# A change to a kernel

A Trainium2 kernel in raw Bass. Each change is traced through the code before it is run; then its result is given, and at the end why.

## The inputs

From the reference program:

~~~python
kernel_name = 'mk_adj_ffn_d2_adj_r2_0356c4'
~~~

The reference program's inputs, by name, type and shape:

~~~text
x: float32 [32, 256, 128]
adj: float32 [32, 256, 256]
L0_gnn_epsilon: float32 []
L0_gnn_W1: float32 [128, 512]
L0_gnn_b1: float32 [512]
L0_gnn_rms_weight: float32 [512]
L0_gnn_W2: float32 [512, 128]
L0_gnn_b2: float32 [128]
L0_ffn_route_id: int32 [64]
L0_ffn_Wi: float32 [256, 128]
L0_ffn_bi: float32 [256]
L0_ffn_Wr: float32 [2, 16, 256, 256]
L0_ffn_br: float32 [2, 16, 256]
L0_ffn_Ws: float32 [2, 1, 256, 256]
L0_ffn_bs: float32 [2, 1, 256]
L0_ffn_Wo: float32 [128, 256]
L0_ffn_bo: float32 [128]
L1_gnn_fc_w: float32 [128, 1024]
L1_gnn_fc_b: float32 [1024]
L1_gnn_q_w: float32 [128, 1]
L1_gnn_q_b: float32 [1]
L1_gnn_k_w: float32 [128, 1]
L1_gnn_k_b: float32 [1]
L1_gnn_fp_w: float32 [1024, 128]
L1_gnn_fp_b: float32 [128]
L1_ffn_Wr: float32 [128, 8]
L1_ffn_W1s: float32 [128, 512]
L1_ffn_b1s: float32 [512]
L1_ffn_W2s: float32 [512, 128]
L1_ffn_b2s: float32 [128]
L1_ffn_W1p: float32 [8, 128, 512]
L1_ffn_b1p: float32 [8, 512]
L1_ffn_W2p: float32 [8, 512, 128]
L1_ffn_b2p: float32 [8, 128]
~~~

## The kernel

This version passes the check below. Parts that the changes do not touch are left out, as marked.

~~~python
from contextlib import ExitStack
import concourse.bass as bass
from concourse import mybir
F32 = mybir.dt.float32
BF16 = mybir.dt.bfloat16
I32 = mybir.dt.int32
ALU = mybir.AluOpType
ACT = mybir.ActivationFunctionType
AX = mybir.AxisListType
P = 128
GRAPHS = 32
TILES = 2
D = 128
NODES = P * TILES
LN_EPS = 1e-5
RMS_EPS = 1e-6
def pair(g):
    return g[0]
def par(g):
    return g[1]
# ... lines 21 to 24 left out
def count(g, each, k=None, back=0):
    n = each * (number(g) - back) + (each if k is None else k)
    return 0 if isinstance(n, int) and number(g) < back else n
def loads(g, back=0):
    return 16 * (pair(g) - back) + 16
def sweep(eng, depth, body, units=GRAPHS):
    first = (depth + 3) // 2 * 2
    def peeled(i):
        return lambda lag: graph(i - lag) if 0 <= i - lag < units else None
    for i in range(first):
        body(peeled(i))
    with eng.Fori(first // 2, units // 2) as j:
        for q in (0, 1):
            body(lambda lag: (j + (q - lag) // 2, (q - lag) % 2))
    for i in range(units, units + depth):
        body(peeled(i))
def one(ap):
    return ap.rearrange("p a d -> p (a d)")
def graph_rows(X, g):
    return one(X[:, bass.ds(pair(g), 1), par(g), :])
def transpose(nc, out, in_, ident):
    return nc.tensor.transpose(out, in_, ident)
def load_gnn0(eng, weights, weights_in, d):
    W1, W2, b1, rmsw, b2 = weights
# ... lines 49 to 63 left out
    router, W1, b1, W2, b2 = weights
# ... lines 65 to 67 left out
def gnn0(nc, outer, X, x_rest_in, ident, mhalf, lneps, rmseps, epsi, WC, WS, gnn0_weights, weights_in, ffn0_weights, ffn0_weights_in, d):
    with ExitStack() as ctx:
        def sb(name, shape, dt=F32):
            return ctx.enter_context(nc.sbuf_tensor(name, shape, dt))
        def two(name, shape, dt=F32):
            return [sb(name + "0", shape, dt), sb(name + "1", shape, dt)]
        def bank(name):
            return ctx.enter_context(nc.psum_tensor(name, [P, 512], F32))
        def sem(name):
            return outer.enter_context(nc.semaphore(name))
        W1, W2, b1, rmsw, b2 = gnn0_weights
        AT = two("a_AT", [P, TILES, NODES])
# ... lines 80 to 85 left out
        hb = two("a_hb", [P, TILES, 512])
# ... lines 87 to 91 left out
        hT = two("a_hT", [P, TILES, 4, P])
        tmp = two("a_tmp", [P, NODES])
        p_agg = bank("a_pagg")
        p_h = [bank("a_ph0"), bank("a_ph1")]
        p_t = [bank("a_pt0"), bank("a_pt1")]
# ... lines 97 to 107 left out
        hidden = sem("a_hidden")
        biased = sem("a_biased")
# ... lines 110 to 113 left out
        turned = sem("a_turned")
        turned_sb = sem("a_turned_sb")
        product = sem("a_product")
# ... lines 117 to 119 left out
        with nc.Block() as block:
# ... lines 121 to 221 left out
            def _(pe):
                pe.wait_ge(weights_in, 16 * 5)
                def body(at):
# ... lines 225 to 237 left out
                    if g := at(4):
                        for t in range(TILES):
                            pe.wait_ge(silu, count(g, 2, t + 1))
                            pe.wait_ge(turned_sb, count(g, 2, t + 1, back=1))
                            for f in range(4):
                                mm = transpose(nc, p_t[t][:, f * P:(f + 1) * P], hn[par(g)][:, t, f * P:(f + 1) * P], ident[:, :])
                            mm.then_inc(turned, 1)
                    if g := at(5):
                        pe.wait_ge(turned_sb, count(g, 2))
                        pe.wait_ge(added, count(g, 2, 1, back=1))
                        for t in range(TILES):
                            for f in range(4):
                                mm = nc.tensor.matmul(p_out[:, t * D:(t + 1) * D], hT[par(g)][:, t, f, :], W2[:, f, :],
# ... lines 251 to 254 left out
HID = 256
def ffn0(nc, outer, X, ident, mhalf, lneps, WC, biases, ids, weights, weights_in, gnn1_raw, gnn1_raw_in, d):
    with ExitStack() as ctx:
        def sb(name, shape, dt=F32):
            return ctx.enter_context(nc.sbuf_tensor(name, shape, dt))
        def two(name, shape, dt=F32):
            return [sb(name + "0", shape, dt), sb(name + "1", shape, dt)]
        def bank(name):
            return ctx.enter_context(nc.psum_tensor(name, [P, 512], F32))
        def sem(name):
            return outer.enter_context(nc.semaphore(name))
# ... lines 266 to 271 left out
        xT = two("b_xT", [P, NODES])
        hT = [two(f"b_hT{l}", [P, 2, NODES]) for l in range(3)]
# ... lines 274 to 276 left out
        p_h = bank("b_ph")
        p_y = [bank("b_py0"), bank("b_py1")]
        p_t = [bank("b_pt0"), bank("b_pt1")]
# ... lines 280 to 283 left out
        x_turned = sem("b_x_turned")
        x_sb = sem("b_x_sb")
# ... lines 286 to 288 left out
        turned = [sem(f"b_turned{l}") for l in range(2)]
        relu = [sem(f"b_relu{l}") for l in range(3)]
        product = sem("b_product")
        added = sem("b_added")
        with nc.Block() as block:
# ... lines 294 to 338 left out
            def _(act):
                act.wait_ge(weights_in, 64)
                def body(at):
# ... lines 342 to 345 left out
                    if g := at(3):
                        act.wait_ge(first, count(g, 1))
                        act.wait_ge(layer[0], count(g, 1, back=2))
                        for k in range(2):
                            act.activation(hT[0][par(g)][:, k, :], p_h[:, k * NODES:(k + 1) * NODES], ACT.Relu, bias=bi[:, k:k + 1]).then_inc(relu[0], 1)
                    for l in range(2):
                        if g := at(5 + 2 * l):
                            act.wait_ge(turned[l], count(g, 1))
                            act.wait_ge((product if l else layer[1]), count(g, 1, back=2))
                            for t in range(TILES):
                                e = act.value_load(ids[0:1, bass.ds(pair(g), 1), par(g) * 2 + t], min_val=0, max_val=EXPERTS0)
                                for k in range(2):
                                    act.activation(hT[l + 1][par(g)][:, k, t * P:(t + 1) * P],
                                                                  p_t[l][:, (2 * k + t) * P:(2 * k + t + 1) * P], ACT.Relu,
                                                                  bias=biases[:, bass.ds(e, 1), 2 * l + k]).then_inc(relu[l + 1], 1)
                sweep(act, 7, body)
            @block.tensor
            def _(pe):
                pe.wait_ge(weights_in, 64)
                def body(at):
                    if g := at(2):
                        pe.wait_ge(normed, count(g, 2))
                        pe.wait_ge(x_sb, count(g, 1, back=1))
                        for t in range(TILES):
                            mm = transpose(nc, p_x[:, t * P:(t + 1) * P], xln[par(g)][:, t, :], ident[:, :])
                        mm.then_inc(x_turned, 1)
                    if g := at(3):
                        pe.wait_ge(x_sb, count(g, 1))
                        pe.wait_ge(relu[0], count(g, 2, back=1))
                        for k in range(2):
                            mm = nc.tensor.matmul(p_h[:, k * NODES:(k + 1) * NODES], Wi[:, k * P:(k + 1) * P], xT[par(g)][:, :], start=True, stop=True)
                        mm.then_inc(first, 1)
                    for l in range(2):
                        if g := at(4 + 2 * l):
                            pe.wait_ge(relu[l], count(g, (4 if l else 2)))
                            pe.wait_ge(layer_sb[l], count(g, 1, back=1))
                            for t in range(TILES):
                                e = pe.value_load(ids[0:1, bass.ds(pair(g), 1), par(g) * 2 + t], min_val=0, max_val=EXPERTS0)
                                for k in range(2):
                                    mm = nc.tensor.matmul(p_y[l][:, t * HID:(t + 1) * HID], hT[l][par(g)][:, k, t * P:(t + 1) * P],
                                                          one(WC[:, l, bass.ds(e, 1), k * HID:(k + 1) * HID]), start=(k == 0), stop=(k == 1))
                            mm.then_inc(layer[l], 1)
                        if g := at(5 + 2 * l):
                            pe.wait_ge(layer_sb[l], count(g, 1))
                            pe.wait_ge(relu[l + 1], count(g, 4, back=1))
                            for t in range(TILES):
                                for k in range(2):
                                    mm = transpose(nc, p_t[l][:, (2 * k + t) * P:(2 * k + t + 1) * P], y[l][par(g)][:, t, k * P:(k + 1) * P], ident[:, :])
                            mm.then_inc(turned[l], 1)
                    if g := at(8):
                        pe.wait_ge(relu[2], count(g, 4))
                        pe.wait_ge(added, count(g, 2, 1, back=1))
                        for t in range(TILES):
                            for k in range(2):
                                mm = nc.tensor.matmul(p_out[:, t * D:(t + 1) * D], hT[2][par(g)][:, k, t * P:(t + 1) * P], Wo[:, k, :],
                                                      start=(k == 0), stop=(k == 1))
                        mm.then_inc(product, 1)
                sweep(pe, 8, body)
HEADS = 8
# ... lines 405 to 407 left out
def gnn1(nc, outer, X, ident, mhalf, lneps, raw, raw_in, route_weights, route_weights_in, d):
    with ExitStack() as ctx:
        def sb(name, shape, dt=F32):
            return ctx.enter_context(nc.sbuf_tensor(name, shape, dt))
        def two(name, shape, dt=F32):
            return [sb(name + "0", shape, dt), sb(name + "1", shape, dt)]
        def bank(name):
            return ctx.enter_context(nc.psum_tensor(name, [P, 512], F32))
        def sem(name):
            return outer.enter_context(nc.semaphore(name))
# ... lines 418 to 447 left out
        E = two("c_E", [P, TILES, HEADS, NODES])
# ... lines 449 to 451 left out
        ET = two("c_ET", [P, 512])
# ... lines 453 to 466 left out
        kept = sem("c_kept")
        x_turned = sem("c_x_turned")
        x_sb = sem("c_x_sb")
# ... lines 470 to 482 left out
        e_turned = sem("c_e_turned")
# ... lines 484 to 489 left out
        with nc.Block() as block:
            @block.sync
            def _(sp):
                load_route(sp, route_weights, route_weights_in, d)
                def body(at):
                    if g := at(0):
                        sp.wait_ge(masked, count(g, 1, back=2))
                        sp.dma_start(AN[par(g)][:, :, :], adj[bass.ds(pair(g), 1), par(g)].rearrange("a p t m -> (a p) t m")).then_inc(adj_in[par(g)], 16)
                sweep(sp, 0, body)
            @block.vector
            def _(dve):
                def body(at):
# ... lines 502 to 539 left out
                    if g := at(7):
                        dve.wait_ge(attended, count(g, 8))
                        dve.wait_ge(kept, count(g, 1))
# ... lines 543 to 549 left out
                    if g := g4:
                        dve.wait_ge(adj_in[par(g)], loads(g))
# ... lines 552 to 556 left out
                        dve.wait_ge(x_sb, count(g, 1))
# ... lines 558 to 565 left out
                    if g := at(1):
                        x = graph_rows(X, g)
                        dve.wait_ge(scale, count(g, 2))
                        dve.wait_ge(x_turned, count(g, 1, back=2))
                        dve.wait_ge(kept, count(g, 1, back=2))
# ... lines 571 to 606 left out
            def _(pool):
                def body(at):
# ... lines 609 to 625 left out
                    if g := at(1):
                        pool.wait_ge(normed, count(g, 2))
                        pool.tensor_tensor(graph_rows(residual, g), f[par(g)][:, :], out_c[:, :, :].rearrange("p t d -> p (t d)"), ALU.add).then_inc(kept, 1)
                sweep(pool, 6, body)
            @block.scalar
            def _(act):
                def body(at):
                    g5, g6 = at(5), at(6)
                    for w in range(8):
                        if g := g6:
                            act.wait_ge(e_turned, count(g, 8, w + 1))
# ... lines 637 to 640 left out
                            act.copy(ET[w % 2][:, :], p_e[w % 2][:, :]).then_inc(e_sb, 1)
                        if g := g5:
                            if w % 2 == 1:
# ... lines 644 to 646 left out
                                act.copy(V[par(g)][:, u // 2, (u % 2) * 512:(u % 2 + 1) * 512], p_v[:, :]).then_inc(values_sb, 1)
                            if w == 0:
                                act.wait_ge(shift_ready, count(g, 2))
                                act.wait_ge(leaky, count(g, 8))
                                act.wait_ge(e_turned, count(g, 8, back=2))
# ... lines 652 to 656 left out
                        if (g := at(2)) and w == 1:
                            act.wait_ge(x_turned, count(g, 1))
                            act.wait_ge(x_late, count(g, 1, back=2))
                            act.wait_ge(qk, count(g, 1, back=2))
                            act.copy(fT[par(g)][:, :], p_x[:, 0:NODES]).then_inc(x_sb, 1)
# ... lines 662 to 667 left out
            def _(pe):
                def body(at):
                    g4, g5, g6 = at(4), at(5), at(6)
                    def logits(h):
                        if g := g4:
# ... lines 673 to 676 left out
                            for t in range(TILES):
                                mm = nc.tensor.matmul(p_k[h % 2][:, t * NODES:(t + 1) * NODES], queriesT[par(g)][:, t * P:(t + 1) * P],
                                                      head_keys[par(g)][:, h, :], start=True, stop=True)
                            mm.then_inc(keys, 1)
# ... lines 681 to 688 left out
                    def turn(w):
                        if g := g6:
# ... lines 691 to 696 left out
                            for k in range(2):
                                for m in range(2):
                                    mm = transpose(nc, p_e[w % 2][:, (2 * k + m) * P:(2 * k + m + 1) * P], E[par(g)][:, t, 2 * u + k, m * P:(m + 1) * P], ident[:, :])
                            mm.then_inc(e_turned, 1)
                    def attend(w):
                        if g := g6:
# ... lines 703 to 707 left out
                            for k in range(2):
                                for m in range(2):
                                    mm = nc.tensor.matmul(p_out[:, t * D:(t + 1) * D], ET[w % 2][:, (2 * k + m) * P:(2 * k + m + 1) * P],
# ... lines 711 to 713 left out
                            mm.then_inc(attended, 1)
                    if g := at(2):
                        pe.wait_ge(normed, count(g, 2))
                        pe.wait_ge(x_sb, count(g, 1, back=1))
                        for t in range(TILES):
                            mm = transpose(nc, p_x[:, t * P:(t + 1) * P], f[par(g)][:, t * D:(t + 1) * D], ident[:, :])
                        mm.then_inc(x_turned, 1)
                    if g := at(3):
                        pe.wait_ge(x_sb, count(g, 1))
# ... lines 723 to 738 left out
def gnn1_weights(nc, outer, values_w, qk_all, qk_c, out_c, pick, is_key, no_key, part1, part2, raw, weights_in):
    with ExitStack() as ctx:
        def sb(name, shape, dt=F32):
            return ctx.enter_context(nc.sbuf_tensor(name, shape, dt))
        def two(name, shape, dt=F32):
            return [sb(name + "0", shape, dt), sb(name + "1", shape, dt)]
        def bank(name):
            return ctx.enter_context(nc.psum_tensor(name, [P, 512], F32))
        def sem(name):
            return outer.enter_context(nc.semaphore(name))
# ... lines 749 to 760 left out
        with nc.Block() as block:
# ... lines 762 to 777 left out
            def _(dve):
                dve.wait_ge(weights_in, 16 * 7)
# ... lines 780 to 805 left out
            def _(pe):
                pe.wait_ge(weights_in, 16 * 7)
# ... lines 808 to 813 left out
                for h in range(HEADS):
                    mm = nc.tensor.matmul(p_c[:, 0:D], fc_b_wide[:, h, :], fp_w[:, h, :], start=(h == 0), stop=(h == HEADS - 1))
                mm.then_inc(products, 1)
EXPERTS = 8
CHOICES = 2
FF = 512
TOKENS = GRAPHS * NODES
SLOT = TILES * P
REGION = TOKENS + SLOT
SLOTS = TOKENS * CHOICES // SLOT + EXPERTS
# ... lines 824 to 828 left out
def route(nc, outer, X, ident, mhalf, lneps, weights, slot_e, slot_row, rows_in, route_weights, weights_in, expert_weights, expert_weights_in, d):
    with ExitStack() as ctx:
        def sb(name, shape, dt=F32):
            return ctx.enter_context(nc.sbuf_tensor(name, shape, dt))
        def two(name, shape, dt=F32):
            return [sb(name + "0", shape, dt), sb(name + "1", shape, dt)]
        def bank(name):
            return ctx.enter_context(nc.psum_tensor(name, [P, 512], F32))
        def sem(name):
            return outer.enter_context(nc.semaphore(name))
        router, W1, b1, W2, b2 = route_weights
# ... lines 840 to 853 left out
        xT = two("d_xT", [P, NODES])
        hT = two("d_hT", [P, 4, NODES])
# ... lines 856 to 863 left out
        both = two("d_both", [P, TILES, EXPERTS])
# ... lines 865 to 869 left out
        row = two("d_row", [P, TILES * CHOICES], I32)
# ... lines 871 to 876 left out
        slot = sb("d_slot", [1, SLOTS])
        slotf = sb("d_slotf", [1, SLOTS])
        past = sb("d_past", [1, SLOTS])
        rowsf = sb("d_rowsf", [1, SLOTS])
        p_x = bank("d_px")
        p_h = [bank("d_ph0"), bank("d_ph1")]
        p_y = bank("d_py")
        p_r = bank("d_pr")
        p_c = bank("d_pc")
        consts, table, padded, spare_rows = (sem(n) for n in ("d_consts", "d_table", "d_padded", "d_spare_rows"))
        scattered = [sem("d_scattered0"), sem("d_scattered1")]
# ... lines 888 to 891 left out
        x_turned = sem("d_x_turned")
        x_sb = sem("d_x_sb")
        logits = sem("d_logits")
        hidden = sem("d_hidden")
        gelu = sem("d_gelu")
        product = sem("d_product")
# ... lines 898 to 905 left out
        def pad(eng, experts):
            eng.wait_ge(table, 3)
            for e in experts:
                r = eng.value_load(last[0:1, e:e + 1], min_val=0, max_val=ROWS - SLOT)
                eng.dma_start(rows_in[bass.ds(r, SLOT), :].rearrange("(t p) d -> p t d", p=P),
                              padding[:, e * TILES:(e + 1) * TILES, :]).then_inc(padded, 16)
            eng.wait_ge(padded, 16 * EXPERTS)
        with nc.Block() as block:
            @block.sync
            def _(sp):
# ... lines 916 to 922 stand in the diff
                for k in range(SPARE_TILES):
                    r = EXPERTS * REGION + k * P
                    sp.dma_start(rows_in[r:r + P, :], padding[:, EXPERTS * TILES + k, :]).then_inc(spare_rows, 16)
                sp.wait_ge(spare_rows, 16 * SPARE_TILES)
                pad(sp, range(0, EXPERTS, 2))
            @block.gpsimd
            def _(pool):
                n = 0
                def made(ins):
                    nonlocal n
# ... lines 933 to 945 left out
                made(pool.iota(slot[:, :], [[1, SLOTS]], base=0, channel_multiplier=0, allow_small_or_imprecise_dtypes=True))
                made(pool.memset(carry[0][:, :], 0.0))
                assert n == 11
                def body(at):
                    if g := at(4):
# ... lines 951 to 954 left out
                        pool.tensor_tensor(waited[par(g)][:, :], ident[:, 0:1], ident[:, 0:1], ALU.mult).then_inc(relay, 1)
                        for t in range(TILES):
                            for k in range(CHOICES):
                                n = t * CHOICES + k
                                pool.indirect_dma_start(
                                    out=rows_in, out_offset=bass.IndirectOffsetOnAxis(ap=row[par(g)][:, n:n + 1], axis=0),
                                    in_=pay[k][par(g)][:, t, :], in_offset=None).then_inc(scattered[par(g)], 16)
# ... lines 962 to 967 left out
                sweep(pool, 4, body)
                for b in range(2):
                    pool.wait_ge(scattered[b], 16 * 4 * (GRAPHS // 2))
            @block.vector
            def _(dve):
                dve.wait_ge(weights_in, 16 * 5)
                dve.wait_ge(consts, 11)
                dve.tensor_copy(padding[:, :, D:ROW].bitcast(I32), dump[:, :].unsqueeze(2)).then_inc(table, 1)
                def body(at):
                    g0, g3, g4 = at(0), at(3), at(4)
                    if g := at(5):
                        x = graph_rows(X, g)
                        dve.wait_ge(product, count(g, 1))
                        dve.tensor_tensor(tmp[par(g)][:, :], p_y[:, 0:NODES], b2[:, :, :].rearrange("p t d -> p (t d)"), ALU.add).then_inc(added, 1)
# ... lines 982 to 1038 left out
                    if g := g3:
# ... lines 1040 to 1042 left out
                        dve.wait_ge(scattered[par(g)], 16 * 4 * pair(g))
                        for k in range(CHOICES):
                            dve.tensor_copy(pay[k][par(g)][:, :, D].bitcast(I32), one_of(target, g, slice(k * TILES, k * TILES + TILES))).then_inc(packed, 1)
                    if g := g0:
                        dve.wait_ge(stats, count(g, 4, TILES))
                    if g := at(1):
                        x = graph_rows(X, g)
                        dve.wait_ge(scale, count(g, 2))
                        dve.wait_ge(x_turned, count(g, 1, back=2))
# ... lines 1052 to 1085 left out
            def _(act):
                act.wait_ge(weights_in, 16 * 5)
                def body(at):
                    if g := at(2):
                        act.wait_ge(x_turned, count(g, 1))
                        act.wait_ge(hidden, count(g, 2, back=2))
                        act.wait_ge(logits, count(g, 1, back=2))
                        act.copy(xT[par(g)][:, :], p_x[:, 0:NODES]).then_inc(x_sb, 1)
                    if g := at(3):
                        act.wait_ge(scattered[par(g)], 16 * 4 * pair(g))
                        for k in range(CHOICES):
                            act.copy(pay[k][par(g)][:, :, 0:D], xn[par(g)][:, :, :]).then_inc(payload, 1)
                        act.wait_ge(product, count(g, 1, back=2))
                        for f in range(4):
                            act.wait_ge(hidden, count(g, 2, f // 2 + 1))
                            act.activation(hT[par(g)][:, f, :], p_h[f // 2][:, (f % 2) * NODES:(f % 2 + 1) * NODES], ACT.Gelu, bias=b1[:, f:f + 1]).then_inc(gelu, 1)
# ... lines 1102 to 1107 left out
            def _(pe):
                pe.wait_ge(weights_in, 16 * 5)
                pe.wait_ge(consts, 11)
                def body(at):
# ... lines 1112 to 1117 left out
                    if g := at(2):
                        pe.wait_ge(normed, count(g, 2))
                        pe.wait_ge(x_sb, count(g, 1, back=1))
                        for t in range(TILES):
                            mm = transpose(nc, p_x[:, t * P:(t + 1) * P], xn[par(g)][:, t, :], ident[:, :])
                        mm.then_inc(x_turned, 1)
                    if g := at(3):
                        pe.wait_ge(x_sb, count(g, 1))
                        pe.wait_ge(picked, count(g, 8, 5, back=1))
                        for t in range(TILES):
                            mm = nc.tensor.matmul(p_r[:, t * EXPERTS:(t + 1) * EXPERTS], xT[par(g)][:, t * P:(t + 1) * P], router[:, :], start=True, stop=True)
                        mm.then_inc(logits, 1)
                    if g := at(4):
                        pe.wait_ge(gelu, count(g, 4))
                        pe.wait_ge(added, count(g, 2, 1, back=1))
                        for t in range(TILES):
                            for f in range(4):
                                mm = nc.tensor.matmul(p_y[:, t * D:(t + 1) * D], hT[par(g)][:, f, t * P:(t + 1) * P], W2[:, f, :],
                                                      start=(f == 0), stop=(f == 3))
                        mm.then_inc(product, 1)
                    if g := at(3):
                        for k in range(2):
                            pe.wait_ge(gelu, count(g, 4, 2 * k + 2, back=1))
                            for f in (2 * k, 2 * k + 1):
                                mm = nc.tensor.matmul(p_h[k][:, (f % 2) * NODES:(f % 2 + 1) * NODES], W1[:, f * P:(f + 1) * P], xT[par(g)][:, :],
                                                      start=True, stop=True)
                            mm.then_inc(hidden, 1)
                sweep(pe, 4, body)
def one_of(table, g, n):
    n = n if isinstance(n, slice) else slice(n, n + 1)
    return one(table[:, bass.ds(pair(g), 1), par(g), n])
def experts(nc, outer, ident, slot_e, slot_row, rows_in, rows_out, expert_weights, weights_in):
    with ExitStack() as ctx:
        def sb(name, shape, dt=F32):
            return ctx.enter_context(nc.sbuf_tensor(name, shape, dt))
        def two(name, shape, dt=F32):
            return [sb(name + "0", shape, dt), sb(name + "1", shape, dt)]
        def bank(name):
            return ctx.enter_context(nc.psum_tensor(name, [P, 512], F32))
        def sem(name):
            return outer.enter_context(nc.semaphore(name))
# ... lines 1159 to 1192 stand in the diff
            @block.sync
# ... lines 1194 to 1200 stand in the diff
            @block.vector
            def _(dve):
# ... lines 1203 to 1296 stand in the diff
    with ExitStack() as ctx:
        def sb(name, shape, dt=F32):
            return ctx.enter_context(nc.sbuf_tensor(name, shape, dt))
        def two(name, shape, dt=F32):
            return [sb(name + "0", shape, dt), sb(name + "1", shape, dt)]
        def bank(name):
            return ctx.enter_context(nc.psum_tensor(name, [P, 512], F32))
        def sem(name):
            return outer.enter_context(nc.semaphore(name))
        y = [[sb(f"f_y{k}{b}", [P, UNIT, D]) for b in range(2)] for k in range(CHOICES)]
# ... lines 1307 to 1309 left out
        yt = rows_out[0:CHOICES * TOKENS, :].rearrange("(k j v t p) d -> k j v p t d", k=CHOICES, v=2, t=UNIT, p=P)
# ... lines 1311 to 1313 left out
        with nc.Block() as block:
            @block.sync
            def _(sp):
                def body(at):
                    if g := at(0):
                        sp.wait_ge(added, count(g, 2 * UNIT, back=2))
                        for k in range(CHOICES):
                            sp.dma_start(y[k][par(g)][:, :, :], yt[k, bass.ds(pair(g), 1), par(g)].rearrange("a p t d -> (a p) t d")).then_inc(y_in[par(g)], 16)
                sweep(sp, 0, body, UNITS)
            @block.vector
            def _(dve):
                def body(at):
                    if g := at(0):
                        dve.wait_ge(y_in[par(g)], 32 * pair(g) + 32)
                        for k in range(CHOICES):
                            if k:
                                dve.wait_ge(added, count(g, 2 * UNIT, UNIT))
                            for t in range(UNIT):
                                x = Xu[:, bass.ds(pair(g), 1), par(g), t, :].rearrange("p a d -> p (a d)")
                                w = Wu[:, bass.ds(pair(g), 1), par(g), t // TILES, k, t % TILES:t % TILES + 1].rearrange("p a d -> p (a d)")
                                dve.scalar_tensor_tensor(out=x, in0=y[k][par(g)][:, t, :], scalar=w, in1=x,
                                                                  op0=ALU.mult, op1=ALU.add).then_inc(added, 1)
                sweep(dve, 0, body, UNITS)
            @block.scalar
            def _(act):
                def body(at):
                    if g := at(0):
                        act.wait_ge(added, count(g, 2 * UNIT))
                        act.dma_start(ot[bass.ds(pair(g), 1), par(g)].rearrange("a p t d -> (a p) t d"),
                                      Xu[:, bass.ds(pair(g), 1), par(g)].rearrange("p a t d -> p (a t) d")).then_inc(stored, 16)
                sweep(act, 0, body, UNITS)
                act.wait_ge(stored, 16 * (UNITS))
def setup(nc, outer, X, x_rest_in, gnn0_weights, gnn0_weights_in, ident, mhalf, lneps, rmseps, epsi, WC, WS, biases, ids, d):
    with ExitStack() as ctx:
        def sb(name, shape, dt=F32):
            return ctx.enter_context(nc.sbuf_tensor(name, shape, dt))
        def two(name, shape, dt=F32):
            return [sb(name + "0", shape, dt), sb(name + "1", shape, dt)]
        def bank(name):
            return ctx.enter_context(nc.psum_tensor(name, [P, 512], F32))
        def sem(name):
            return outer.enter_context(nc.semaphore(name))
# ... lines 1356 to 1361 left out
        with nc.Block() as block:
            @block.sync
            def _(sp):
# ... lines 1365 to 1368 left out
                sp.dma_start(eps[:, :], d["a_eps"].partition_broadcast(P)).then_inc(small_in, 16)
# ... lines 1370 to 1379 left out
            def _(pool):
                pool.memset(ident[:, :], 0.0).then_inc(ident_ready, 1)
# ... lines 1382 to 1388 left out
            def _(dve):
# ... lines 1390 to 1398 left out
                for l in range(2):
                    for k in range(2):
                        w = WS[:, l, k * HID + k * P:k * HID + (k + 1) * P]
                        step(dve.tensor_tensor(w, w, ident[:, :], ALU.add))
# ... lines 1403 to 1412 left out
def program(nc, d, out):
    with ExitStack() as outer:
        sb = lambda name, shape, dt=F32: outer.enter_context(nc.sbuf_tensor(name, shape, dt))
        X = sb("X", [P, GRAPHS // 2, 2, TILES * D])
        ident = sb("ident", [P, P])
# ... lines 1418 to 1420 left out
        ids = sb("ids", [1, GRAPHS // 2, 4], I32)
        sem = lambda name: outer.enter_context(nc.semaphore(name))
# ... lines 1423 to 1426 left out
        route_weights = [sb("d_" + name, shape) for name, shape in
                         (("router", [P, EXPERTS]), ("W1", [P, FF]), ("b1", [P, 4]), ("W2", [P, 4, D]), ("b2", [P, TILES, D]))]
        with ExitStack() as ab:
# ... lines 1430 to 1434 left out
            gnn0_weights = [sb2("a_" + name, shape) for name, shape in
                            (("W1", [P, 512]), ("W2", [P, 4, D]), ("b1", [P, 512]), ("rmsw", [P, 512]), ("b2", [P, 2, D]))]
            ffn0_weights = [sb2("b_" + name, shape) for name, shape in
                            (("Wi", [P, HID]), ("bi", [P, 2]), ("Wo", [P, 2, D]), ("bo", [P, 2, D]))]
            setup(nc, outer, X, x_rest_in, gnn0_weights, gnn0_in, ident, mhalf, lneps, rmseps, epsi, WC, WS, biases, ids, d)
            gnn0(nc, outer, X, x_rest_in, ident, mhalf, lneps, rmseps, epsi, WC, WS, gnn0_weights, gnn0_in, ffn0_weights, ffn0_in, d)
            ffn0(nc, outer, X, ident, mhalf, lneps, WC, biases, ids, ffn0_weights, ffn0_in, gnn1_raw, gnn1_in, d)
        gnn1(nc, outer, X, ident, mhalf, lneps, gnn1_raw, gnn1_in, route_weights, route_in, d)
        weights = sb("weights", [P, GRAPHS // 2, 2, CHOICES * TILES])
        slot_e = sb("slot_e", [1, SLOTS // 2, 2], I32)
        slot_row = sb("slot_row", [1, SLOTS // 2, 2], I32)
        rows_in = nc.dram_tensor("rows_in", (ROWS, ROW), F32).ap()
# ... lines 1447 to 1453 stand in the diff
        combine(nc, outer, X, weights, rows_out, out)
def kernel(**inputs):
    import numpy as np
    import concourse.bacc as bacc
    from concourse.bass_utils import run_bass_kernel_spmd as run
    v = {k: np.asarray(a) for k, a in inputs.items()}
    c = np.ascontiguousarray
    half = lambda w: w.reshape(*w.shape[:-1], 2, P)
    arrays = {
        "x": v["x"],
        "adj": v["adj"],
        "adjT": c(v["adj"].transpose(0, 2, 1).reshape(GRAPHS, TILES, P, NODES).transpose(0, 2, 1, 3)),
        "a_eps": v["L0_gnn_epsilon"].reshape(1),
        "a_W1": v["L0_gnn_W1"], "a_W2": v["L0_gnn_W2"], "a_b1": v["L0_gnn_b1"], "a_rmsw": v["L0_gnn_rms_weight"],
        "a_b2x2": c(np.stack([v["L0_gnn_b2"]] * 2)),
        "route": v["L0_ffn_route_id"].reshape(1, 64),
        "b_WiT": c(v["L0_ffn_Wi"].T), "b_bi": c(v["L0_ffn_bi"].reshape(2, P).T),
        "WrT": c(half(v["L0_ffn_Wr"]).transpose(4, 0, 1, 3, 2).reshape(P, 2, EXPERTS0, 2 * HID)),
        "WsT": c(half(v["L0_ffn_Ws"][:, 0]).transpose(3, 0, 2, 1).reshape(P, 2, 2 * HID)),
        "brT": c(half(v["L0_ffn_br"]).transpose(3, 1, 0, 2).reshape(P, EXPERTS0, 4)),
        "bsT": c(half(v["L0_ffn_bs"][:, 0]).transpose(2, 0, 1).reshape(P, 4)),
        "b_WoT": c(v["L0_ffn_Wo"].T), "b_box2": c(np.stack([v["L0_ffn_bo"]] * 2)),
        "c_fc_wT": c(v["L1_gnn_fc_w"].reshape(D, HEADS, D).transpose(2, 1, 0)), "c_fp_w": v["L1_gnn_fp_w"],
# ... lines 1477 to 1483 stand in the diff
    d = {k: nc.dram_tensor("in_" + k, a.shape, mybir.dt.from_np(a.dtype), kind="ExternalInput").ap() for k, a in arrays.items()}
    out = nc.dram_tensor("out", (GRAPHS, NODES, D), F32, kind="ExternalOutput").ap()
    program(nc, d, out)
    r = run(nc, [{"in_" + k: c(a) for k, a in arrays.items()}], core_ids=[0])
    return r.results[0]["out"]
~~~

## The check

Each version is built for the chip and then run in the instruction-level simulator with its race detector on. The run must end, and the outputs must be finite and agree with the reference within bounds. A version can fail by a data race, a semaphore race, a deadlock, NaN or inf, wrong values, a read of memory that it has not written, or a refusal by the build. The simulator fills memory that was never written with NaN and refuses most reads of bytes that still belong to an earlier tile.

## Change 1, to the kernel above

~~~diff
--- before.py
+++ after.py
@@ -916,7 +916,7 @@
                 W1e, b1e, W2e, b2e = expert_weights
                 sp.dma_start(W1e[:, :, :], d["e_W1"].rearrange("e p f -> p e f")).then_inc(expert_weights_in, 16)
                 sp.dma_start(W2e[:, :, :].rearrange("p e (f n) -> p (e f) n", n=D), d["e_W2"].rearrange("e (f p) n -> p (e f) n", p=P)).then_inc(expert_weights_in, 16)
-                sp.dma_start(b1e[:, :, :], d["e_b1"].partition_broadcast(P)).then_inc(expert_weights_in, 16)
+                sp.dma_start(b1e[:, :, :], d["e_b1T"]).then_inc(expert_weights_in, 16)
                 sp.dma_start(b2e[:, :, :], d["e_b2x2"].partition_broadcast(P)).then_inc(expert_weights_in, 16)
                 sp.wait_ge(consts, 11)
                 sp.wait_ge(table, 1)
@@ -1159,34 +1159,29 @@
         W1, b1, W2, b2 = expert_weights
         xg = two("e_xg", [P, TILES, ROW])
         xT = two("e_xT", [P, NODES])
+        W1_here = two("e_W1_here", [P, FF])
+        hT = two("e_hT", [P, 4, NODES])
+        y = two("e_y", [P, TILES, D])
         to0 = two("e_to0", [P, TILES], I32)
         to1 = two("e_to1", [P, TILES], I32)
         to2 = two("e_to2", [P, TILES], I32)
-        to3 = two("e_to3", [P, TILES], I32)
-        hb = two("e_hb", [P, TILES, FF])
-        hg = two("e_hg", [P, TILES, FF])
-        hT = two("e_hT", [P, TILES, 4, P])
-        y = two("e_y", [P, TILES, D])
         waited = two("e_waited", [P, 1])
         p_x = bank("e_px")
-        p_h = [bank("e_ph0"), bank("e_ph1")]
-        p_t = [bank("e_pt0"), bank("e_pt1")]
+        p_h = [[bank(f"e_ph{q}{k}") for k in range(2)] for q in range(2)]
         p_y = [bank("e_py0"), bank("e_py1")]
         rows_here = [sem("e_rows_here0"), sem("e_rows_here1")]
         scattered = [sem("e_scattered0"), sem("e_scattered1")]
         relay = sem("e_relay")
         x_turned = sem("e_x_turned")
         x_sb = sem("e_x_sb")
+        W1_ready = sem("e_W1_ready")
         hidden = sem("e_hidden")
-        biased = sem("e_biased")
+        gelu = sem("e_gelu")
+        product = sem("e_product")
+        result = sem("e_result")
+        kept = sem("e_kept")
         moved = sem("e_moved")
-        gelu = sem("e_gelu")
-        turned = sem("e_turned")
-        turned_sb = sem("e_turned_sb")
-        product = sem("e_product")
         aimed = sem("e_aimed")
-        sent = sem("e_sent")
-        result = sem("e_result")
         def expert(eng, s):
             return eng.value_load(one(slot_e[0:1, bass.ds(pair(s), 1), par(s):par(s) + 1]), min_val=0, max_val=EXPERTS - 1)
         with nc.Block() as block:
@@ -1194,7 +1189,8 @@
             def _(sp):
                 def body(at):
                     if s := at(0):
-                        sp.wait_ge(x_sb, count(s, 2, back=2))
+                        sp.wait_ge(kept, count(s, 1, back=2))
+                        sp.wait_ge(x_turned, count(s, 1, back=2))
                         r = sp.value_load(one(slot_row[0:1, bass.ds(pair(s), 1), par(s):par(s) + 1]), min_val=0, max_val=ROWS - SLOT)
                         sp.dma_start(xg[par(s)][:, :, :], rows_in[bass.ds(r, SLOT), :].rearrange("(t p) d -> p t d", p=P)).then_inc(rows_here[par(s)], 16)
                 sweep(sp, 0, body, SLOTS)
@@ -1203,94 +1199,80 @@
                 dve.wait_ge(weights_in, 64)
                 def body(at):
                     if s := at(5):
-                        dve.wait_ge(sent, count(s, 1, back=2))
+                        dve.wait_ge(scattered[par(s)], 16 * TILES * pair(s))
                         dve.wait_ge(moved, count(s, 1))
                         dve.tensor_copy(to2[par(s)][:, :], to1[par(s)][:, :]).then_inc(aimed, 1)
+                        e = expert(dve, s)
+                        dve.wait_ge(product, count(s, 1))
+                        dve.tensor_tensor(y[par(s)][:, :, :].rearrange("p t d -> p (t d)"), p_y[par(s)][:, 0:TILES * D], one(b2[:, bass.ds(e, 1), :]), ALU.add).then_inc(result, 1)
                     if s := at(1):
+                        e = expert(dve, s)
+                        dve.wait_ge(hidden, count(s, 4, back=2))
+                        dve.tensor_copy(W1_here[par(s)][:, :], one(W1[:, bass.ds(e, 1), :])).then_inc(W1_ready, 1)
                         dve.wait_ge(x_turned, count(s, 1))
-                        dve.wait_ge(hidden, count(s, 2, back=2))
                         dve.tensor_copy(xT[par(s)][:, :], p_x[:, 0:NODES]).then_inc(x_sb, 1)
-                    if s := at(6):
-                        dve.wait_ge(product, count(s, 1))
-                        dve.wait_ge(scattered[par(s)], 16 * TILES * pair(s))
-                        dve.wait_ge(aimed, count(s, 1))
-                        dve.tensor_copy(to3[par(s)][:, :], to2[par(s)][:, :]).then_inc(sent, 1)
-                        e = expert(dve, s)
-                        dve.tensor_tensor(y[par(s)][:, :, :].rearrange("p t d -> p (t d)"), p_y[par(s)][:, 0:TILES * D], one(b2[:, bass.ds(e, 1), :]), ALU.add).then_inc(result, 1)
                     if s := at(3):
                         dve.wait_ge(aimed, count(s, 1, back=2))
-                        dve.wait_ge(x_sb, count(s, 2))
+                        dve.wait_ge(kept, count(s, 1))
                         dve.tensor_copy(to1[par(s)][:, :], to0[par(s)][:, :]).then_inc(moved, 1)
                     if s := at(1):
+                        dve.wait_ge(rows_here[par(s)], loads(s))
                         dve.wait_ge(moved, count(s, 1, back=2))
-                        dve.tensor_copy(to0[par(s)][:, :], xg[par(s)][:, :, D].bitcast(I32)).then_inc(x_sb, 1)
-                    if s := at(2):
-                        e = expert(dve, s)
-                        dve.wait_ge(gelu, count(s, 2, back=2))
-                        for t in range(TILES):
-                            dve.wait_ge(hidden, count(s, 2, t + 1))
-                            dve.tensor_tensor(hb[par(s)][:, t, :], p_h[t][:, :], one(b1[:, bass.ds(e, 1), :]), ALU.add).then_inc(biased, 1)
-                sweep(dve, 6, body, SLOTS)
+                        dve.tensor_copy(to0[par(s)][:, :], xg[par(s)][:, :, D].bitcast(I32)).then_inc(kept, 1)
+                sweep(dve, 5, body, SLOTS)
             @block.gpsimd
             def _(pool):
                 def body(at):
-                    if s := at(6):
-                        pool.wait_ge(sent, count(s, 1))
+                    if s := at(5):
+                        pool.wait_ge(aimed, count(s, 1))
                         pool.wait_ge(result, count(s, 1))
                         pool.wait_ge(relay, count(s, 1, back=2))
                         pool.tensor_tensor(waited[par(s)][:, :], ident[:, 0:1], ident[:, 0:1], ALU.mult).then_inc(relay, 1)
                         for t in range(TILES):
-                            pool.indirect_dma_start(out=rows_out, out_offset=bass.IndirectOffsetOnAxis(ap=to3[par(s)][:, t:t + 1], axis=0),
+                            pool.indirect_dma_start(out=rows_out, out_offset=bass.IndirectOffsetOnAxis(ap=to2[par(s)][:, t:t + 1], axis=0),
                                                                     in_=y[par(s)][:, t, :], in_offset=None).then_inc(scattered[par(s)], 16)
-                sweep(pool, 6, body, SLOTS)
+                sweep(pool, 5, body, SLOTS)
                 for b in range(2):
                     pool.wait_ge(scattered[b], 16 * TILES * (SLOTS // 2))
             @block.scalar
             def _(act):
+                act.wait_ge(weights_in, 64)
                 def body(at):
                     if s := at(3):
-                        act.wait_ge(turned, count(s, 2, back=2))
-                        for t in range(TILES):
-                            act.wait_ge(biased, count(s, 2, t + 1))
-                            act.activation(hg[par(s)][:, t, :], hb[par(s)][:, t, :], ACT.Gelu).then_inc(gelu, 1)
-                    if s := at(4):
+                        e = expert(act, s)
                         act.wait_ge(product, count(s, 1, back=2))
-                        for t in range(TILES):
-                            act.wait_ge(turned, count(s, 2, t + 1))
-                            act.copy(hT[par(s)][:, t, :, :].rearrange("p f n -> p (f n)"), p_t[t][:, :]).then_inc(turned_sb, 1)
-                sweep(act, 4, body, SLOTS)
+                        for f in range(4):
+                            act.wait_ge(hidden, count(s, 4, f + 1))
+                            act.activation(hT[par(s)][:, f, :], p_h[par(s)][f // 2][:, (f % 2) * NODES:(f % 2 + 1) * NODES], ACT.Gelu,
+                                           bias=b1[:, bass.ds(e, 1), f]).then_inc(gelu, 1)
+                sweep(act, 3, body, SLOTS)
             @block.tensor
             def _(pe):
                 pe.wait_ge(weights_in, 64)
                 def body(at):
                     if s := at(1):
                         pe.wait_ge(rows_here[par(s)], loads(s))
-                        pe.wait_ge(x_sb, count(s, 2, 1, back=1))
+                        pe.wait_ge(x_sb, count(s, 1, back=1))
                         for t in range(TILES):
                             mm = transpose(nc, p_x[:, t * P:(t + 1) * P], xg[par(s)][:, t, 0:D], ident[:, :])
                         mm.then_inc(x_turned, 1)
                     if s := at(4):
-                        for t in range(TILES):
-                            pe.wait_ge(gelu, count(s, 2, t + 1))
-                            pe.wait_ge(turned_sb, count(s, 2, t + 1, back=1))
-                            for f in range(4):
-                                mm = transpose(nc, p_t[t][:, f * P:(f + 1) * P], hg[par(s)][:, t, f * P:(f + 1) * P], ident[:, :])
-                            mm.then_inc(turned, 1)
-                    if s := at(5):
-                        pe.wait_ge(turned_sb, count(s, 2))
+                        pe.wait_ge(gelu, count(s, 4))
                         pe.wait_ge(result, count(s, 1, back=2))
                         e = expert(pe, s)
                         for t in range(TILES):
                             for f in range(4):
-                                mm = nc.tensor.matmul(p_y[par(s)][:, t * D:(t + 1) * D], hT[par(s)][:, t, f, :], one(W2[:, bass.ds(e, 1), f * D:(f + 1) * D]), start=(f == 0), stop=(f == 3))
+                                mm = nc.tensor.matmul(p_y[par(s)][:, t * D:(t + 1) * D], hT[par(s)][:, f, t * P:(t + 1) * P],
+                                                      one(W2[:, bass.ds(e, 1), f * D:(f + 1) * D]), start=(f == 0), stop=(f == 3))
                         mm.then_inc(product, 1)
                     if s := at(2):
-                        pe.wait_ge(x_sb, count(s, 2, 1))
-                        pe.wait_ge(biased, count(s, 2, back=1))
-                        e = expert(pe, s)
-                        for t in range(TILES):
-                            nc.tensor.matmul(p_h[t][:, :], xT[par(s)][:, t * P:(t + 1) * P], one(W1[:, bass.ds(e, 1), :]), start=True, stop=True).then_inc(hidden, 1)
-                sweep(pe, 5, body, SLOTS)
+                        pe.wait_ge(x_sb, count(s, 1))
+                        pe.wait_ge(W1_ready, count(s, 1))
+                        pe.wait_ge(gelu, count(s, 4, back=2))
+                        for f in range(4):
+                            nc.tensor.matmul(p_h[par(s)][f // 2][:, (f % 2) * NODES:(f % 2 + 1) * NODES], W1_here[par(s)][:, f * P:(f + 1) * P],
+                                             xT[par(s)][:, :], start=True, stop=True).then_inc(hidden, 1)
+                sweep(pe, 4, body, SLOTS)
 UNIT = 4 * TILES
 UNITS = GRAPHS // 4
 def combine(nc, outer, X, weights, rows_out, out):
@@ -1447,7 +1429,7 @@
         rows_out = nc.dram_tensor("rows_out", (CHOICES * TOKENS + PAD_TILES * P, D), F32).ap()
         with ExitStack() as de:
             expert_weights = [de.enter_context(nc.sbuf_tensor(name, [P, EXPERTS, width], F32))
-                              for name, width in (("e_W1", FF), ("e_b1", FF), ("e_W2", 4 * D), ("e_b2", TILES * D))]
+                              for name, width in (("e_W1", FF), ("e_b1", 4), ("e_W2", 4 * D), ("e_b2", TILES * D))]
             expert_weights_in = outer.enter_context(nc.semaphore("e_weights_in"))
             route(nc, outer, X, ident, mhalf, lneps, weights, slot_e, slot_row, rows_in, route_weights, route_in, expert_weights, expert_weights_in, d)
             experts(nc, outer, ident, slot_e, slot_row, rows_in, rows_out, expert_weights, expert_weights_in)
@@ -1477,7 +1459,7 @@
         "c_fc_bT": c(v["L1_gnn_fc_b"].reshape(HEADS, D).T), "c_qk_w": c(np.concatenate([v["L1_gnn_q_w"], v["L1_gnn_k_w"]], 1)),
         "d_router": v["L1_ffn_Wr"], "d_W1s": v["L1_ffn_W1s"], "d_W2s": v["L1_ffn_W2s"],
         "d_b1sT": c(v["L1_ffn_b1s"].reshape(4, P).T), "d_b2sx2": c(np.stack([v["L1_ffn_b2s"]] * 2)),
-        "e_W1": v["L1_ffn_W1p"], "e_W2": v["L1_ffn_W2p"], "e_b1": v["L1_ffn_b1p"], "e_b2x2": c(np.stack([v["L1_ffn_b2p"]] * 2, 1).reshape(EXPERTS, TILES * D)),
+        "e_W1": v["L1_ffn_W1p"], "e_W2": v["L1_ffn_W2p"], "e_b1T": c(v["L1_ffn_b1p"].reshape(EXPERTS, 4, P).transpose(2, 0, 1)), "e_b2x2": c(np.stack([v["L1_ffn_b2p"]] * 2, 1).reshape(EXPERTS, TILES * D)),
         "c_q_b": v["L1_gnn_q_b"], "c_k_b": v["L1_gnn_k_b"], "c_fp_bx2": c(np.stack([v["L1_gnn_fp_b"]] * 2)),
     }
     nc = bacc.Bacc("TRN2", target_bir_lowering=False, num_devices=1)
~~~

### Trace

1. The diff in order.
 - Load hunk: `b1e` comes from `d["e_b1T"]` without a partition broadcast.
 - Buffers: `to3`, `hb`, `hg`, `p_t` leave. `W1_here` [P,512] arrives, `hT` becomes [P,4,256], `p_h` becomes 2x2 banks. Semaphores `biased`, `turned`, `turned_sb`, `sent` leave; `W1_ready` and `kept` arrive.
 - SP: waits on `kept` and `x_turned`.
 - DVE: the scatter index chain is shortened to `to2`, `y` moves to stage 5, and a weight copy is added.
 - Pool: stage 5, reading `to2`.
 - ACT: one stage, Gelu with bias straight from `p_h`.
 - PE: hidden product transposed, W2 product at stage 4.
 - Width of `e_b1` goes 512 to 4; host array `e_b1T`.

2. Bias shapes. `v["L1_ffn_b1p"].reshape(EXPERTS, 4, P).transpose(2, 0, 1)` is [128, 8, 4], and `b1e` is [P, 8, 4]. `b1[:, bass.ds(e, 1), f]` is [P, 1], one value per hidden row f*128+p. That is the row layout of the transposed hidden block, since `W1_here[:, f*P:(f+1)*P]` as stationary gives output partitions of hidden unit f*128+p. ACT newly reads `b1`, and `act.wait_ge(weights_in, 64)` was added for it: four loads of 16. Closed.

3. Space. SBUF loses two [P,2,512] pairs, one [P,2] pair and the wide bias, and gains one [P,512] pair; it shrinks. Banks: `p_x` 1, `p_h` 4, `p_y` 2, so 7 of 8. Closed.

4. `xg`. SLOTS = 8192*2/256 + 8 = 72. For slot 2, SP waits `kept` >= 1 and `x_turned` >= 1, the two reads of slot 0 (DVE's index copy, PE's transposes). For slot 71 it waits 70 of each, slot 69. `rows_here[par]` has both waiters past before the next DMA on it. Closed.

5. Index chain. `to0` of slot s waits `moved` >= s-1, slot s-2. `to1` waits `kept` >= s+1 and `aimed` >= s-1. `to2` waits `moved` >= s+1 and `scattered[par(s)]` >= 32*pair(s). For slot 40 that is 640, all 20 earlier even scatters at 32 each. Pool then waits `aimed` 41 and `result` 41. Does `y` lose its cover by moving? No, the same `scattered` wait comes earlier in the same DVE block. Closed.

6. `W1_here` and `xT`. DVE waits `hidden` >= 4(s-2)+4, so slot s-2's four matmuls are finished, then writes both. PE waits `x_sb` >= s+1 and `W1_ready` >= s+1 before reading. The next transposes into `p_x` wait `x_sb` >= s, the copy of slot s-1. Closed.

7. Deadlock. In trip i, PE stage 1 needs `x_sb` of slot i-2, given in DVE trip i-1. That trip needs `product` of slot i-6, from PE trip i-2. PE stage 4 needs `gelu` of slot i-4, which needs `hidden` from PE trip i-2, and `result` of slot i-6, from DVE trip i-1. PE stage 2 needs `W1_ready` of slot i-2, in DVE trip i-1, which waits `hidden` of slot i-4 from PE trip i-2. DVE stage 3 of trip i needs `aimed` of slot i-5, issued earlier in that trip. Every edge points backward; trips 0, 40 and the tail keep the same distances. Closed.

8. `hT` and `p_y`. ACT waits `product` >= s-1 before rewriting `hT[par]`; PE waits `gelu` >= 4(s+1) before reading it. `p_y[par]` waits `result` >= s-1, and `product` is raised once after both halves, so DVE reads the bank only when it is complete. Closed.

9. `p_h`. The writer: for f in 0..3, a matmul into `p_h[par(s)][f // 2]`, columns (f % 2)*256 onward, each with its own `.then_inc(hidden, 1)`. The reader: `act.wait_ge(hidden, count(s, 4, f + 1))`, then the Gelu on the same columns. A bank is 512 fp32, so f=0 and f=1 share bank `p_h[par][0]`, and f=2, f=3 share `p_h[par][1]`. Reuse across slots is covered by `gelu` >= 4(s-2)+4. Is the pair within one slot covered?

10. Slot 0: the f=0 matmul raises `hidden` to 1. ACT, waiting for 1, begins reading columns 0:256 of bank 0 over 128 partitions. PE, with no wait between f=0 and f=1, is writing columns 256:512 of the same bank. Nothing orders the f=1 write against the f=0 read: the ACT wait is 1, not 2, and PE's last `gelu` wait was for slot s-2. For slot 40: `hidden` = 161 releases ACT while the 162nd matmul writes; likewise 163 against 164.

11. Can ACT be held back by something else? Its other wait is `product` >= s-1, raised by PE stage 4 of trip s+2, which sits in program order just before stage 2 of slot s in that same trip. So ACT can be at the `hidden` wait when f=0 completes. For slots 0 and 1 the product wait is 0, so nothing holds it. The column ranges do not overlap, but the Trainium skill's PSUM page states that a TensorE write and a ScalarE read on the same bank and quadrant at once collide even at disjoint columns, and that the guard must be by bank. Route's twin has `hidden` raised once per two f, and ACT waits `f // 2 + 1`; here that grouping is absent.

12. Weighing. Shapes, space, the index chain, buffers and progress all close. The one open place is the half-bank handoff in `p_h`, met as early as slot 0 and repeated twice per slot. It would produce no hang and the addressed elements are disjoint, so it should appear as a PSUM bank conflict between PE's write and ACT's read, reported before any value comparison.

Verdict before the run: it fails with a data race (chance of passing: 9 in 100).

### Result

The version failed with a data race.

~~~text
PsumBankConflict: PSUM bank conflict (core 0): Activation READ(e_ph00) and the earlier PE WRITE(e_ph00) both use PSUM bank 1, partitions 0-31, and nothing orders them: the earlier instruction is PE instruction #4802 and engine Activation is only synchronized with PE instructions through #4801.
Prior Instruction I-11943 :  PE Matmult out=[dt.float32@e_ph00_set+256:[[512, 128], [1, 256]]] in=[dt.float32@e_xT0_set:[[256, 128], [1, 256]], dt.float32@e_W1_here0_set+128:[[512, 128], [1, 128]]] start_tensor_calc=True stop_tensor_calc=True tile_size=(128, 128) tile_position=(0, 0)  update:S[e_hidden]++1
Current Instruction I-11566 : ACT Activation out=[dt.float32@e_hT0_set:[[1024, 128], [1, 256]]] in=[dt.float32@e_ph00_set:[[512, 128], [1, 256]], dt.float32@e_b1_set:R[Activation_tmp_11564][[32, 128], [4, 1]], 1, 0] func=ActivationFunctionType.Gelu  update:S[e_gelu]++1
~~~

## Trying a fix

Steps 9 and 10 found this fault. The message's Matmult writes e_ph00+256 (f=1, PE #4802); its Activation reads e_ph00 from 0 (f=0), synchronized only through #4801. The repair tried here makes each Gelu's `hidden` count cover both matmuls of its bank.

~~~diff
--- before.py
+++ after.py
@@ -1243,5 +1243,5 @@
                         act.wait_ge(product, count(s, 1, back=2))
                         for f in range(4):
-                            act.wait_ge(hidden, count(s, 4, f + 1))
+                            act.wait_ge(hidden, count(s, 4, f // 2 * 2 + 2))
                             act.activation(hT[par(s)][:, f, :], p_h[par(s)][f // 2][:, (f % 2) * NODES:(f % 2 + 1) * NODES], ACT.Gelu,
                                            bias=b1[:, bass.ds(e, 1), f]).then_inc(gelu, 1)
~~~

The waits within slot s become 4s+2, 4s+2, 4s+4, 4s+4, so no Gelu starts before its bank is complete. PE issues each pair without needing a Gelu of that slot, so no cycle arises. Increments and the other `hidden` waits keep their counts, and reuse still waits for all four Gelus of slot s-2. Space is unchanged. The remaining risk is a fault behind this first stop, in the new bias or index path, though steps 2 and 5 hold on recount. Chance of passing: 93 in 100.

The patched version passed the check.

The pass confirms that holding each Gelu for both matmuls of its bank closes the conflict in the simulator, and that no second fault was hidden behind it; the patched version was not run on a chip. It cures the fault and keeps the change whole. It gives up the overlap of the f=0 and f=2 Gelus with the second matmul of their banks. PE's increments could be mended instead, one per pair as in `route`, with ACT's and DVE's `hidden` counts rescaled.

## Why change 1 failed

The deciding rule is in the Trainium skill's PSUM page: TensorE writes against ScalarE reads in one bank and quadrant were measured to collide, with wrong reads, even at disjoint columns, so a chip is exposed too.

Before the change each hidden matmul filled a whole bank, `p_h[t][:, :]`, and DVE waited `count(s, 2, t + 1)` before reading it. One increment per matmul was then also one per bank.

The trace in hindsight. The verdict before the run was right, and by the real cause. Steps 9 to 11 decided it and they hold: the shared bank, the early release of ACT, and the lack of any other wait that would hold ACT back.

The totals recount: 161 and 162, 163 and 164 for slot 40, 640 for the scatter wait, 72 slots, 7 banks. The `hidden` counts rest on `number`, whose lines are left out. The closures of steps 2 to 8 are borne out in the simulator by the patched version, which keeps that code and alters only ACT's `hidden` count.

To carry over. When a change gives each matmul its own semaphore increment, check whether the next matmul writes the same PSUM bank and quadrant: that write and the read must be ordered, either by a reader that waits for the later write or by a write that waits for the read, even where the columns are disjoint.
